# A change to a kernel

A Trainium2 kernel in Tile. Each change is traced through the code before it is run; then its result is given, and at the end why.

## The inputs

From the reference program:

~~~python
kernel_name = 'mk_recurrent_d1_jaxref_r8_0770d9'
_drawn_inputs = setup_inputs
def setup_inputs(seed: int=0):
    np.random.seed(seed)
    _w = jnp.asarray
    def _L0_attn_setup():
        import jax, jax.numpy as jnp
        import numpy as np
        K_FACTOR = 0.5
        key = jax.random.key(seed)
        k1, k2, k3, k4 = jax.random.split(key, 4)
        B, S, H, I = (1, 256, 512, 1376)
        x = jax.random.normal(k1, (B, S, H), dtype=jnp.float32)
        w_gate = jax.random.normal(k2, (I, H), dtype=jnp.float32) * 0.02
        w_up = jax.random.normal(k3, (I, H), dtype=jnp.float32) * 0.02
        w_down = jax.random.normal(k4, (H, I), dtype=jnp.float32) * 0.02
        return {'x': x, 'w_gate': w_gate, 'w_up': w_up, 'w_down': w_down}
    _L0_attn_in = _L0_attn_setup()
    def _L0_ffn_setup():
        import jax, jax.numpy as jnp
        import numpy as np
        DIM = 512
        INTER = 128
        E = 16
        GROUPS = 4
        LIM = 2
        K = 2
        SHARED_INTER = 2 * INTER
        SCALE = 1.0
        key = jax.random.key(seed)
        ks = jax.random.split(key, 16)
        def n(k, shape, s=0.02):
            return jax.random.normal(k, shape, jnp.float32) * s
        return {'x': jax.random.normal(ks[0], (1, 256, DIM), jnp.float32), 'router_w': n(ks[1], (DIM, E)), 'router_b': n(ks[2], (E,)), 'router_bias': n(ks[3], (E,), 1.0), 'ew1': n(ks[4], (E, DIM, INTER)), 'eb1': n(ks[5], (E, INTER)), 'ew2': n(ks[6], (E, DIM, INTER)), 'eb2': n(ks[7], (E, INTER)), 'ew3': n(ks[8], (E, INTER, DIM)), 'eb3': n(ks[9], (E, DIM)), 'sw1': n(ks[10], (DIM, SHARED_INTER)), 'sb1': n(ks[11], (SHARED_INTER,)), 'sw2': n(ks[12], (DIM, SHARED_INTER)), 'sb2': n(ks[13], (SHARED_INTER,)), 'sw3': n(ks[14], (SHARED_INTER, DIM)), 'sb3': n(ks[15], (DIM,))}
    _L0_ffn_in = _L0_ffn_setup()
    _d = {'L0_attn_x': _L0_attn_in['x'], 'L0_attn_w_gate': _L0_attn_in['w_gate'], 'L0_attn_w_up': _L0_attn_in['w_up'], 'L0_attn_w_down': _L0_attn_in['w_down'], 'L0_ffn_router_w': _L0_ffn_in['router_w'], 'L0_ffn_router_b': _L0_ffn_in['router_b'], 'L0_ffn_router_bias': _L0_ffn_in['router_bias'], 'L0_ffn_ew1': _L0_ffn_in['ew1'], 'L0_ffn_eb1': _L0_ffn_in['eb1'], 'L0_ffn_ew2': _L0_ffn_in['ew2'], 'L0_ffn_eb2': _L0_ffn_in['eb2'], 'L0_ffn_ew3': _L0_ffn_in['ew3'], 'L0_ffn_eb3': _L0_ffn_in['eb3'], 'L0_ffn_sw1': _L0_ffn_in['sw1'], 'L0_ffn_sb1': _L0_ffn_in['sb1'], 'L0_ffn_sw2': _L0_ffn_in['sw2'], 'L0_ffn_sb2': _L0_ffn_in['sb2'], 'L0_ffn_sw3': _L0_ffn_in['sw3'], 'L0_ffn_sb3': _L0_ffn_in['sb3']}
    _x0 = _d['L0_attn_x']
    _d['L0_attn_x'] = jax.random.normal(jax.random.fold_in(jax.random.key(seed), 1), (4, 256, 512), dtype=_x0.dtype)
    del _x0
    return _d
def setup_inputs(seed=0):
    import zlib
    import numpy as np
    out = dict(_drawn_inputs(seed))
    spreads = {}
    factors = {}
    for name, (base, spread) in spreads.items():
        noise = np.random.default_rng([zlib.crc32(name.encode()), seed]).standard_normal(out[name].shape)
        drawn = base * np.exp(spread * noise) if base else spread * noise
        out[name] = jnp.asarray(drawn.astype(out[name].dtype))
    for name, factor in factors.items():
        out[name] = (out[name] * factor).astype(out[name].dtype)
    return out
~~~

## The kernel

This version passes the check below. Parts that the changes do not touch are left out, as marked.

~~~python
from contextlib import ExitStack
import concourse.bass as bass
import concourse.tile as tile
from concourse import mybir
from concourse.bass import ts
from concourse.masks import make_identity
from concourse._compat import with_exitstack
F32 = mybir.dt.float32
F16 = mybir.dt.float16
BF16 = mybir.dt.bfloat16
I32 = mybir.dt.int32
AF = mybir.ActivationFunctionType
ALU = mybir.AluOpType
AX = mybir.AxisListType
PSUM = bass.MemoryType.PSUM
DRAM = bass.MemoryType.DRAM
P = 128
H = 512
HC = H // P
I = 1376
IC = (I + P - 1) // P
K_DROP = I // 2
N_TOK = 1024
HALF = 512
TPH = HALF // P
E = 16
NG = 4
EPG = E // NG
NCH = E + 2
# ... lines 30 to 37 stand in the diff
    wg: bass.AP,
    wu: bass.AP,
    wd: bass.AP,
    wexp: bass.AP,
    bcols: bass.AP,
    b3: bass.AP,
    rw: bass.AP,
    rb: bass.AP,
    rbias: bass.AP,
    out: bass.AP,
):
    nc = tc.nc
    const = ctx.enter_context(tc.tile_pool(name="const", bufs=1))
    big = ctx.enter_context(tc.tile_pool(name="big", bufs=1))
    rows = ctx.enter_context(tc.tile_pool(name="rows", bufs=1))
    work = ctx.enter_context(tc.tile_pool(name="work", bufs=2))
    small = ctx.enter_context(tc.tile_pool(name="small", bufs=2))
    route = ctx.enter_context(tc.tile_pool(name="route", bufs=1))
    dram = ctx.enter_context(tc.tile_pool(name="dram", bufs=2, space=DRAM))
    ps = ctx.enter_context(tc.tile_pool(name="ps", bufs=4, space=PSUM))
    ps_y = ctx.enter_context(tc.tile_pool(name="ps_y", bufs=4, space=PSUM))
    def psum(name):
        return ps.tile([P, 512], F32, tag="mm", name=name)
    NT = N_TOK // P
    x_sb = big.tile([P, NT, H], F32, tag="x", name="x_sb")
    for t in range(NT):
        nc.sync.dma_start(x_sb[:, t, :], x[ts(t, P), :])
    wg_sb = big.tile([P, HC, I], F32, tag="wg", name="wg_sb")
    for c in range(HC):
        nc.sync.dma_start(wg_sb[:, c, :], wg[ts(c, P), :])
    rw_sb = const.tile([P, HC, E], F32, tag="rw", name="rw_sb")
    nc.gpsimd.dma_start(rw_sb, rw)
    rb_sb = const.tile([P, E], F32, tag="rb", name="rb_sb")
    nc.gpsimd.dma_start(rb_sb, rb.partition_broadcast(P))
    rbias_sb = const.tile([P, E], F32, tag="rbias", name="rbias_sb")
    nc.gpsimd.dma_start(rbias_sb, rbias.partition_broadcast(P))
    bcols_sb = const.tile([P, 2 * NCH], F32, tag="bcols", name="bcols_sb")
    nc.gpsimd.dma_start(bcols_sb, bcols)
    b3_sb = const.tile([E + 1, H], F32, tag="b3", name="b3_sb")
    nc.gpsimd.dma_start(b3_sb, b3)
    wu_sb = big.tile([P, HC, I], F32, tag="wu", name="wu_sb")
    wd_sb = big.tile([P, IC, H], F32, tag="wd", name="wd_sb")
    def load_down_weights():
        for c in range(HC):
            nc.gpsimd.dma_start(wu_sb[:, c, :], wu[ts(c, P), :])
        full = I // P
        nc.gpsimd.dma_start(
            wd_sb[:, :full, :], wd[: full * P, :].rearrange("(c p) h -> p c h", p=P)
        )
        nc.gpsimd.dma_start(wd_sb[: I - full * P, full, :], wd[full * P :, :])
    ident = const.tile([P, P], F32, tag="ident", name="ident")
    make_identity(nc, ident)
    eps_sb = const.tile([P, 1], F32, tag="eps", name="eps_sb")
    nc.vector.memset(eps_sb, EPS)
    order = const.tile([P, E], F32, tag="order", name="order")
    nc.gpsimd.iota(
        order, [[-1, E]], base=E, channel_multiplier=0, allow_small_or_imprecise_dtypes=True
    )
    ones = const.tile([P, I], BF16, tag="ones", name="ones")
    nc.gpsimd.memset(ones, 1.0)
    xnT = big.tile([P, HC, N_TOK], F32, tag="xnT", name="xnT")
    mv = const.tile([P, NT, 2], F32, tag="mv", name="mv")
    rstd = const.tile([P, NT], F32, tag="rstd", name="rstd")
    def layernorm(half):
        t0 = half * TPH
        for t in range(t0, t0 + TPH):
            st = small.tile([P, 6], F32, tag="st", name=f"st{t}")
            nc.vector.bn_stats(st, x_sb[:, t, :])
# ... lines 106 to 108 left out
        ve = small.tile([P, TPH], F32, tag="ve", name=f"ve{half}")
        nc.vector.tensor_single_scalar(ve, var, EPS, ALU.add)
        sd = small.tile([P, TPH], F32, tag="sd", name=f"sd{half}")
        nc.scalar.activation(sd, var, AF.Sqrt, bias=eps_sb)
# ... lines 113 to 119 left out
        for t in range(t0, t0 + TPH):
            xn = work.tile([P, H], F32, tag="h", name=f"xn{t}", bufs=3)
# ... lines 122 to 124 left out
            pt = psum(f"pt{t}")
# ... lines 126 to 128 left out
    def bc(ap, n):
        return ap.unsqueeze(2).to_broadcast([P, TPH, n])
    def top2(v, n, tag):
        w = order[:, E - n :].unsqueeze(1).to_broadcast([P, TPH, n])
        marks = []
        for step in range(2):
            m = route.tile([P, TPH], F32, tag="tm", name=f"tm{tag}{step}")
            nc.vector.tensor_reduce(m, v, AX.X, ALU.max)
            pr = route.tile([P, TPH, n], F32, tag=f"pr{n}", name=f"pr{tag}{step}")
            nc.vector.tensor_tensor(pr, v, bc(m, n), ALU.is_equal)
            nc.vector.tensor_tensor(pr, pr, w, ALU.mult)
            f = route.tile([P, TPH], F32, tag="tf", name=f"tf{tag}{step}")
            nc.vector.tensor_reduce(f, pr, AX.X, ALU.max)
            oh = route.tile([P, TPH, n], F32, tag=f"oh{n}_{step}", name=f"oh{tag}{step}")
            nc.vector.tensor_tensor(oh, pr, bc(f, n), ALU.is_equal)
            marks.append(oh)
            if step == 0:
                v2 = route.tile([P, TPH, n], F32, tag=f"v2{n}", name=f"v2{tag}")
                nc.vector.scalar_tensor_tensor(v2, oh, NEG, v, ALU.mult, ALU.add)
                v = v2
        both = route.tile([P, TPH, n], F32, tag=f"both{n}", name=f"both{tag}")
        nc.vector.tensor_add(both, marks[0], marks[1])
        return both
    def router(half):
        t0 = half * TPH
# ... lines 154 to 164 left out
        lg = route.tile([P, TPH, E], F32, tag="lg", name=f"lg{half}")
# ... lines 166 to 168 left out
        mx = route.tile([P, TPH], F32, tag="mx", name=f"mx{half}")
        nc.vector.tensor_reduce(mx, lg, AX.X, ALU.max)
        nc.vector.tensor_tensor(lg, lg, bc(mx, E), ALU.subtract)
        sc = route.tile([P, TPH, E], F32, tag="sc", name=f"sc{half}")
        nc.scalar.activation(sc, lg, AF.Exp)
        sm = route.tile([P, TPH], F32, tag="sm", name=f"sm{half}")
# ... lines 175 to 180 left out
        gm = route.tile([P, TPH, NG], F32, tag="gm", name=f"gm{half}")
# ... lines 182 to 184 left out
        keep = top2(gm, NG, f"g{half}")
        nc.vector.tensor_scalar(keep, keep, -1.0, -NEG, ALU.add, ALU.mult)
        mk = route.tile([P, TPH, E], F32, tag="mk", name=f"mk{half}")
# ... lines 188 to 193 left out
        gate = top2(mk, E, f"e{half}")
# ... lines 195 to 207 left out
        for lo, n in COLS:
# ... lines 209 to 223 left out
        def __init__(self, tiles, on_act, name):
            self.tiles, self.on_act, self.name = tiles, on_act, name
            self.cand = small.tile([P, len(tiles)], I32, tag=f"cand{on_act}", name=f"cand{name}")
            nc.vector.memset(self.cand.bitcast(F32), 2.0)
            self.bit = 30
# ... lines 229 to 263 left out
        def finish(self):
            while self.bit >= 0:
                self.step()
            n = len(self.tiles)
            if self.on_act:
                one = small.tile([P, n], I32, tag="one", name=f"one{self.name}")
                nc.vector.memset(one, 1)
                nxt = small.tile([P, n], I32, tag="nxt", name=f"nxt{self.name}")
                nc.vector.tensor_tensor(nxt, self.cand, one, ALU.add)
                cnt = small.tile([P, n], F32, tag="cntx", name=f"cntx{self.name}")
                for i in range(n):
                    self.count(i, cnt[:, i : i + 1], nxt.bitcast(F32)[:, i : i + 1])
                up = small.tile([P, n], I32, tag="up", name=f"up{self.name}")
                nc.vector.tensor_single_scalar(up, cnt, float(K_DROP - 1), ALU.is_le)
                nc.vector.tensor_tensor(self.cand, self.cand, up, ALU.add)
            return self.cand.bitcast(F32)
    def drop_smallest(t, s, a, thr):
        junk = work.tile([P, I], BF16, tag="junk_d", name=f"jl{t}", bufs=1)
        below = small.tile([P, 1], F32, tag="below", name=f"below{t}")
        nc.vector.tensor_scalar(junk, a, thr, None, ALU.is_lt, ALU.add, accum_out=below)
# ... lines 284 to 292 left out
        w = work.tile([P, 3 * H], F32, tag="wexp", name=f"wexp{half}_{e}")
        nc.sync.dma_start(w, wexp[e])
        return w
    def moe(half, gT, gd, each):
        cols = slice(half * HALF, (half + 1) * HALF)
        y = []
        for j in range(TPH):
            py = ps_y.tile([P, H], F32, tag="y", name=f"py{half}_{j}")
            nc.tensor.matmul(py, gT[:, ts(j, P)], b3_sb, start=True, stop=False)
            y.append(py)
        def up(e):
            w = load_expert(half, e)
            gb = None
            if e < E:
                gb = work.tile([P, HALF], F32, tag="gb", name=f"gb{half}_{e}", bufs=3)
                nc.sync.dma_start(gb, gd[e].partition_broadcast(P))
            pa, pb = psum(f"pa{half}_{e}"), psum(f"pb{half}_{e}")
            for k, pk in enumerate((pa, pb)):
                for c in range(HC):
                    nc.tensor.matmul(
                        pk,
                        w[:, k * H + c * P : k * H + (c + 1) * P],
                        xnT[:, c, cols],
                        start=(c == 0),
                        stop=(c == HC - 1),
                    )
            h = work.tile([P, HALF], F32, tag="h", name=f"h{half}_{e}", bufs=3)
            nc.scalar.activation(h, pa, AF.Silu, bias=bcols_sb[:, e : e + 1])
            nc.vector.scalar_tensor_tensor(
                h, pb, bcols_sb[:, NCH + e : NCH + e + 1], h, ALU.add, ALU.mult
            )
            if gb is not None:
                nc.gpsimd.tensor_tensor(h, h, gb, ALU.mult)
            return w, h
# ... lines 327 to 340 left out
        for j in range(TPH):
            gj = work.tile([P, H], F32, tag="g", name=f"g{half}_{j}", bufs=TPH)
            nc.scalar.activation(gj, y[j], AF.Silu)
            g.append(gj)
        return g
    def up_down(t, s, g):
        for lo, n in COLS:
            pu = psum(f"pu{t}_{lo}")
            for c in range(HC):
                nc.tensor.matmul(
                    pu[:, :n],
                    xnT[:, c, ts(t, P)],
                    wu_sb[:, c, lo : lo + n],
                    start=(c == 0),
                    stop=(c == HC - 1),
                )
            nc.vector.tensor_mul(s[:, lo : lo + n], s[:, lo : lo + n], pu[:, :n])
        sT = work.tile([P, IC, P], F32, tag="sT", name=f"sT{t}", bufs=1)
        for c0 in range(0, IC, 4):
            n = min(4, IC - c0)
            pt = psum(f"ps{t}_{c0}")
            for c in range(c0, c0 + n):
                w = min(P, I - c * P)
                nc.tensor.transpose(pt[:w, ts(c - c0, P)], s[:, c * P : c * P + w], ident)
            full = min(n, I // P - c0)
            nc.scalar.copy(
                sT[:, c0 : c0 + full, :],
                pt[:, : full * P].rearrange("p (c n) -> p c n", c=full),
            )
            if full < n:
                w = I - (c0 + full) * P
                nc.scalar.copy(sT[:w, c0 + full, :], pt[:w, ts(full, P)])
        po = psum(f"po{t}")
        for c in range(IC):
            w = min(P, I - c * P)
            nc.tensor.matmul(
                po, sT[:w, c, :], wd_sb[:w, c, :], start=(c == 0), stop=(c == IC - 1)
            )
        nc.vector.tensor_mul(g, po, g)
        nc.gpsimd.tensor_tensor(g, g, x_sb[:, t, :], ALU.add)
        nc.sync.dma_start(out[ts(t, P), :], g)
    for half in range(2):
        layernorm(half)
    load_down_weights()
    routed = [router(half) for half in range(2)]
    S, A = {}, {}
    def half_moe(half):
        t0 = half * TPH
        searches = [
            Search([A[t0], A[t0 + 1]], False, f"d{half}"),
            Search([A[t0 + 2], A[t0 + 3]], True, f"a{half}"),
        ]
        def each(e):
            if e < E:
                for _ in range(2):
                    for q in searches:
                        q.step()
            elif e == E:
                for i, q in enumerate(searches):
                    thr = q.finish()
                    for k in range(2):
                        t = t0 + 2 * i + k
                        drop_smallest(t, S[t], A[t], thr[:, k : k + 1])
        return moe(half, *routed[half], each)
    for t in range(TPH):
        S[t], A[t] = gate_proj(t)
    g0 = half_moe(0)
    for j in range(TPH):
        up_down(j, S[j], g0[j])
        S[TPH + j], A[TPH + j] = gate_proj(TPH + j)
# ... lines 411 to 416 stand in the diff
    def experts(routed, shared):
        sh = shared.reshape(H, 2, P).transpose(1, 0, 2)
        w = np.concatenate([routed, sh], 0)
        return w.reshape(NCH, HC, P, P).transpose(0, 2, 1, 3).reshape(NCH, P, H)
    w3 = np.concatenate([a["L0_ffn_ew3"], a["L0_ffn_sw3"].reshape(2, P, H)], 0)
    wexp = np.concatenate(
        [
            experts(a["L0_ffn_ew1"], a["L0_ffn_sw1"]),
            experts(a["L0_ffn_ew2"], a["L0_ffn_sw2"]),
            w3,
        ],
        2,
    )
    bcols = np.concatenate(
        [
            a["L0_ffn_eb1"],
            a["L0_ffn_sb1"].reshape(2, P),
            a["L0_ffn_eb2"],
            a["L0_ffn_sb2"].reshape(2, P),
        ],
        0,
    ).T
    arrays = {
        "x": a["L0_attn_x"].reshape(N_TOK, H),
        "wg": a["L0_attn_w_gate"].T,
        "wu": a["L0_attn_w_up"].T,
        "wd": a["L0_attn_w_down"].T,
        "wexp": wexp,
        "bcols": bcols,
        "b3": np.concatenate([a["L0_ffn_eb3"], a["L0_ffn_sb3"][None]], 0),
        "rw": a["L0_ffn_router_w"].reshape(HC, P, E).transpose(1, 0, 2),
        "rb": a["L0_ffn_router_b"],
        "rbias": a["L0_ffn_router_bias"],
    }
    return {k: np.ascontiguousarray(v) for k, v in arrays.items()}
def kernel(**inputs):
    import concourse.bacc as _bacc
    import concourse.tile as _tile
    from concourse import mybir as _mybir
    from concourse.bass_utils import run_bass_kernel_spmd as _run
    nc = _bacc.Bacc("TRN2", target_bir_lowering=False, num_devices=1)
    arrays, args = {}, []
    for name, a in _layout(inputs).items():
        arrays[f"in_{name}_dram"] = a
        args.append(
            nc.dram_tensor(f"in_{name}_dram", a.shape, _mybir.dt.from_np(a.dtype), kind="ExternalInput").ap()
        )
    args.append(nc.dram_tensor("out_0_dram", (N_TOK, H), F32, kind="ExternalOutput").ap())
    with _tile.TileContext(nc) as tc:
        swiglu_topk_gated_by_moe_kernel(tc, *args)
    r = _run(nc, [arrays], core_ids=[0])
    return r.results[0]["out_0_dram"].reshape(inputs["L0_attn_x"].shape)
~~~

## The check

Each version is built for the chip and then run in the instruction-level simulator with its race detector on. The run must end, and the outputs must be finite and agree with the reference within bounds. A version can fail by a data race, a semaphore race, a deadlock, NaN or inf, wrong values, a read of memory that it has not written, or a refusal by the build. The simulator fills memory that was never written with NaN and refuses most reads of bytes that still belong to an earlier tile. Tile gives a tile its slot at its first write; tiles of one tag take their slots in the order in which the code first writes them, while other ready work may be reordered; a deadlock over slots is found when the kernel is built. The race detector takes semaphore waits and drains, with what follows from them, as order. Queue order serves between TensorE's matmuls and transposes, except in the row-tile case below; on another engine it does not order a compute instruction's write after an earlier compute instruction's read, whatever the distance. It also counts as data races, when nothing orders them, two engines on one PSUM bank and 32-partition quadrant, reads included; two matmuls from different row tiles of one tiling mode into one bank and quadrant; and two Pool instructions in which different Q7 cores both read or both write the same 16 partitions, the cores being counted from each operand's start partition. A wait on an engine's compute instruction covers its earlier compute instructions. Most reads of SBUF or PSUM bytes last written under another tensor's name are refused, padding included.

## Change 1, to the kernel above

~~~diff
--- before.py
+++ after.py
@@ -30,8 +30,22 @@
 EPS = 1e-5
 NEG = -3.0e38
 COLS = [(0, 512), (512, 512), (1024, I - 1024)]
+AIM = K_DROP + 3.5
+C0 = 0.78
+DENS = 0.6135
+NEAR = 3.6**2
+GAINS = (1.0, 1.0, 0.5, 0.5, 0.5)
+ROW_BUFS = 4
+X_BUFS = 4
+WA = 4 * N_TOK + 14 * P
+SLOTS = 2
+GW = I + E
+A11, A12, A21, A22, S1, S2, S4 = range(7)
+S3 = A21
+AT = {"m1": 0, "m6": 3, "m7": 4, "m5": 6, "c22": 7, "m2": 8, "m3": 9, "m4": 12, "done": 13}
+PERIOD = 7
 @with_exitstack
-def swiglu_topk_gated_by_moe_kernel(
+def general_path(
     ctx: ExitStack,
     tc: tile.TileContext,
     x: bass.AP,
@@ -411,6 +425,747 @@
     g1 = half_moe(1)
     for j in range(TPH):
         up_down(TPH + j, S[TPH + j], g1[j])
+@with_exitstack
+def quick_path(
+    ctx: ExitStack,
+    tc: tile.TileContext,
+    x: bass.AP,
+    wg: bass.AP,
+    wu: bass.AP,
+    wd: bass.AP,
+    wexp: bass.AP,
+    bcols: bass.AP,
+    b3: bass.AP,
+    rw: bass.AP,
+    rb: bass.AP,
+    rbias: bass.AP,
+    out: bass.AP,
+    flag: bass.AP,
+):
+    nc = tc.nc
+    NT = N_TOK // P
+    NP = NT // 2
+    const = ctx.enter_context(tc.tile_pool(name="const", bufs=1))
+    big = ctx.enter_context(tc.tile_pool(name="big", bufs=1))
+    rows = ctx.enter_context(tc.tile_pool(name="rows", bufs=1))
+    work = ctx.enter_context(tc.tile_pool(name="work", bufs=2))
+    small = ctx.enter_context(tc.tile_pool(name="small", bufs=2))
+    route = ctx.enter_context(tc.tile_pool(name="route", bufs=1))
+    ps = ctx.enter_context(tc.tile_pool(name="ps", bufs=8, space=PSUM))
+    def psum(name):
+        return ps.tile([P, 512], F32, tag="mm", name=name)
+    ctx.enter_context(tc.manual_schedule())
+    def load_x(t, again=""):
+        xt = work.tile([P, H], F32, tag="x", name=f"x{again}{t}", bufs=X_BUFS)
+        nc.sync.dma_start(xt, x[ts(t, P), :])
+        return xt
+    wg_sb = big.tile([P, HC * GW], F32, tag="wA", name="wg_sb").rearrange("p (c n) -> p c n", c=HC)
+    wg_v = wg.rearrange("(c p) n -> p c n", p=P)
+    GQ = GW // 4
+    UQ = I // 4
+    def load_wg(q):
+        hi = min((q + 1) * GQ, I)
+        nc.sync.dma_start(wg_sb[:, :, q * GQ : hi], wg_v[:, :, q * GQ : hi])
+    X = {0: load_x(0)}
+    load_wg(0)
+    X[NP] = load_x(NP)
+    load_wg(2)
+    load_wg(1)
+    nc.sync.dma_start(wg_sb[:, :, I:], rw)
+    load_wg(3)
+    for t in (1, NP + 1):
+        X[t] = load_x(t)
+    zeros = work.tile([P, HALF], F32, tag="m", name="zeros")
+    nc.vector.memset(zeros, 0.0)
+    pw = psum("pw")
+    def warm(n):
+        nc.tensor.matmul(pw[:, :n], zeros[:, :P], zeros[:, :n], start=True, stop=True)
+    for n in (512, 512):
+        warm(n)
+    nc.scalar.activation(zeros[:, :1], zeros[:, :1], AF.Silu)
+    ident = const.tile([P, P], F32, tag="ident", name="ident")
+    make_identity(nc, ident)
+    rb_sb = const.tile([P, E], F32, tag="rb", name="rb_sb")
+    nc.gpsimd.dma_start(rb_sb, rb.partition_broadcast(P))
+    rbias_sb = const.tile([P, E], F32, tag="rbias", name="rbias_sb")
+    nc.gpsimd.dma_start(rbias_sb, rbias.partition_broadcast(P))
+    bcols_sb = const.tile([P, 2 * NCH], F32, tag="bcols", name="bcols_sb")
+    nc.gpsimd.dma_start(bcols_sb, bcols)
+    ones = const.tile([P, P], F32, tag="ones", name="ones")
+    nc.gpsimd.memset(ones, 1.0)
+    def iota(n, step, base, mult, name):
+        v = const.tile([P, n], F32, tag=name, name=name)
+        nc.gpsimd.iota(
+            v, [[step, n]], base=base, channel_multiplier=mult, allow_small_or_imprecise_dtypes=True
+        )
+        return v
+    order = iota(E, -1, E, 0, "order")
+    iota8 = iota(8, 1, K_DROP, 0, "iota8")
+    rowid = iota(3, 1, 3 * P * E, 3, "rowid")
+    expid = iota(1, 0, E, 0, "expid")
+    xs = big.tile([P, 7, 2, HALF], F32, tag="xs", name="xs")
+    mv = const.tile([P, NP, 2, 2], F32, tag="mv", name="mv")
+    rstd = const.tile([P, NP, 2], F32, tag="rstd", name="rstd")
+    def stats(j, k):
+        st = small.tile([P, 6], F32, tag="st", name=f"st{j}_{k}")
+        nc.vector.bn_stats(st, X[j + NP * k])
+        nc.vector.bn_aggr(mv[:, j, k, :], st)
+    def scale(j, k, n):
+        r = rstd[:, j, k : k + n]
+        ve = small.tile([P, n], F32, tag="ve", name=f"ve{j}_{k}")
+        nc.vector.tensor_single_scalar(ve, mv[:, j, k : k + n, 1], EPS, ALU.add)
+        ri = r.bitcast(I32)
+        nc.vector.tensor_single_scalar(ri, ve.bitcast(I32), 1, ALU.logical_shift_right)
+        nc.vector.tensor_scalar(ri, ri, -1.0, float(0x5F3759DF), ALU.mult, ALU.add)
+        q = small.tile([P, n], F32, tag="q", name=f"q{j}_{k}")
+        for _ in range(3):
+            nc.vector.tensor_mul(q, r, r)
+            nc.vector.tensor_mul(q, q, ve)
+            nc.vector.tensor_scalar(q, q, -0.5, 1.5, ALU.mult, ALU.add)
+            nc.vector.tensor_mul(r, r, q)
+    def centred(j, k, scaled=True):
+        xn = work.tile([P, H], F32, tag="xn", name=f"xn{j + NP * k}")
+        mean = mv[:, j, k, 0:1]
+        if scaled:
+            nc.vector.tensor_scalar(
+                xn, X[j + NP * k], mean, rstd[:, j, k : k + 1], ALU.subtract, ALU.mult
+            )
+        else:
+            nc.vector.tensor_scalar(xn, X[j + NP * k], mean, None, ALU.subtract)
+        return xn
+    def turn(j, k, xn):
+        pt = psum(f"pt{j + NP * k}")
+        for c in range(HC):
+            nc.tensor.transpose(pt[:, ts(c, P)], xn[:, ts(c, P)], ident)
+        nc.scalar.copy(
+            xs[:, 2 * k : 2 * k + 2, :, ts(j, P)],
+            pt.rearrange("p (b c n) -> p b c n", b=2, c=2),
+        )
+    def sums(j):
+        def blk(b):
+            return xs[:, b, :, ts(j, P)]
+        nc.vector.tensor_add(blk(S1), blk(A21), blk(A22))
+        nc.vector.tensor_sub(blk(S2), blk(S1), blk(A11))
+        nc.vector.tensor_sub(blk(S3), blk(A11), blk(A21))
+        nc.vector.tensor_sub(blk(S4), blk(A12), blk(S2))
+    def weight_sums(eng, b11, b21, b12, b22, t1, t2, t4):
+        eng.tensor_sub(t1, b12, b11)
+        eng.tensor_sub(t2, b22, t1)
+        eng.tensor_sub(t4, b21, t2)
+        eng.tensor_sub(b12, b22, b12)
+    class Unit:
+        wide = HALF
+        def acc(self, which):
+            return psum(f"p{which}{self.name}")[:, : self.n]
+        def copy(self, which):
+            v = work.tile([P, HALF], F32, tag=which, name=f"{which}{self.name}")[:, : self.n]
+            nc.scalar.copy(v, self.al)
+            return v
+        def m1(self):
+            self.al = self.acc("al")
+            self.mm(self.al, A11, "b11", True)
+            self.m = self.copy("m")
+        def m6(self):
+            self.mm(self.al, S2, "t2", False)
+            self.u = self.copy("u")
+        def m7(self):
+            self.be = self.acc("be")
+            self.mm(self.be, S3, "b12", True)
+        def m5(self):
+            self.mm(self.al, S1, "t1", False)
+            self.v = self.copy("v")
+        def c22(self):
+            self.out22()
+        def m2(self):
+            self.de = self.acc("de")
+            self.mm(self.de, A12, "b21", True)
+            self.out11()
+        def m3(self):
+            self.mm(self.al, S4, "b22", False)
+            self.out12()
+        def m4(self):
+            self.mm(self.be, A22, "t4", False)
+            self.out21()
+        def done(self):
+            pass
+    def mul_acc(acc, terms, first):
+        for i, (a, b) in enumerate(terms):
+            nc.tensor.matmul(
+                acc, a, b, start=first and i == 0, stop=i == len(terms) - 1,
+                skip_group_check=not first,
+            )
+    def tsum(tag, n, name):
+        return big.tile([P, GW], F32, tag=tag, name=name)[:, : 2 * n].rearrange(
+            "p (c n) -> p c n", c=2
+        )
+    def blocks(w, n, names):
+        d = {"b11": w[:, 0:2, :n], "b21": w[:, 2:4, :n], "b12": w[:, 0:2, n:], "b22": w[:, 2:4, n:]}
+        for k in ("t1", "t2", "t4"):
+            d[k] = tsum(k, n, f"{k}{names}")
+        return d
+    KEYS = ("b11", "b21", "b12", "b22", "t1", "t2", "t4")
+    def sum_quarter(d, lo, n, eng):
+        weight_sums(eng, *(d[k][:, :, lo : lo + n] for k in KEYS))
+    lg = route.tile([P, NT, E], F32, tag="lg", name="lg")
+    asum = const.tile([P, NT], F32, tag="asum", name="asum")
+    S, A = {}, {}
+    for j in range(NP):
+        for k in range(2):
+            S[j + NP * k] = rows.tile([P, GW], F32, tag=f"s{j}_{k}", name=f"s{j}_{k}")
+    class Columns(Unit):
+        def __init__(self, name, d, j, q, n, half):
+            self.name, self.d, self.j, self.q, self.n = f"{name}{j}_{q}", d, j, q, n
+            self.top, self.bot = S[j], S[j + NP]
+            self.l, self.r = slice(q * n, (q + 1) * n), slice(half + q * n, half + (q + 1) * n)
+        def mm(self, acc, blk, key, first):
+            lo = self.q * self.n
+            mul_acc(
+                acc,
+                [
+                    (xs[:, blk, c, ts(self.j, P)], self.d[key][:, c, lo : lo + self.n])
+                    for c in range(2)
+                ],
+                first,
+            )
+    class Gate(Columns):
+        def out22(self):
+            nc.vector.tensor_tensor(self.bot[:, self.r], self.be, self.v, ALU.add)
+        def out11(self):
+            nc.vector.tensor_tensor(self.top[:, self.l], self.de, self.m, ALU.add)
+        def out12(self):
+            hi = min(self.r.stop, I)
+            n = hi - self.r.start
+            nc.scalar.activation(self.top[:, self.r.start : hi], self.al[:, :n], AF.Silu)
+            if hi == I:
+                nc.vector.tensor_tensor(lg[:, self.j, :], self.al[:, n:], rb_sb, ALU.add)
+        def out21(self):
+            nc.vector.tensor_tensor(self.bot[:, self.l], self.be, self.u, ALU.add)
+            if self.q:
+                nc.vector.tensor_tensor(lg[:, self.j + NP, :], self.bot[:, I:], rb_sb, ALU.add)
+        def done(self):
+            if self.q:
+                half = GW // 2
+                nc.scalar.activation(self.top[:, :half], self.top[:, :half], AF.Silu)
+                nc.scalar.activation(self.bot[:, :I], self.bot[:, :I], AF.Silu)
+    def gate_plain(t, q):
+        n, j, k = GQ, t % NP, t // NP
+        pz = psum(f"pz{t}_{q}")[:, :n]
+        mul_acc(
+            pz,
+            [
+                (xs[:, 2 * k + c // 2, c % 2, ts(j, P)], wg_sb[:, c, q * n : (q + 1) * n])
+                for c in range(HC)
+            ],
+            True,
+        )
+        hi = min((q + 1) * n, I)
+        w = hi - q * n
+        r = rstd[:, 0, 0:1] if t == 0 else 1.0
+        nc.scalar.activation(S[t][:, q * n : hi], pz[:, :w], AF.Silu, scale=r)
+        if hi == I:
+            if t == 0:
+                nc.vector.scalar_tensor_tensor(
+                    lg[:, t, :], pz[:, w:], r, rb_sb, ALU.mult, ALU.add
+                )
+            else:
+                nc.vector.tensor_tensor(lg[:, t, :], pz[:, w:], rb_sb, ALU.add)
+    bad = const.tile([P, NT + 1], F32, tag="bad", name="bad")
+    def absolute(j):
+        for k in range(2):
+            t = j + NP * k
+            A[t] = rows.tile([P, I], F32, tag="row", name=f"a{t}", bufs=ROW_BUFS)
+            nc.scalar.activation(
+                A[t], S[t][:, :I], AF.Abs, accum_out=asum[:, 2 * j + k : 2 * j + k + 1]
+            )
+            yield
+    def search(j):
+        n, t0 = 2, 2 * j
+        a = [A[j], A[j + NP]]
+        def col(name, m=n):
+            return small.tile([P, m], F32, tag=name, name=f"{name}{j}")
+        total = asum[:, t0 : t0 + n]
+        c = col("c")
+        nc.vector.tensor_single_scalar(c, total, C0 / I, ALU.mult)
+        slope = small.tile([P, len(GAINS), n], F32, tag="slope", name=f"slope{j}")
+        for k, gain in enumerate(GAINS):
+            nc.vector.tensor_single_scalar(
+                slope[:, k, :], total, -gain / (DENS * I * I), ALU.mult
+            )
+        yield
+        d, m = col("d"), col("m_")
+        for k in range(len(GAINS)):
+            junk = work.tile([P, I], BF16, tag="junk", name=f"ja{j}_{k}", bufs=1)
+            nc.scalar.activation(
+                junk, a[0], AF.Sign, bias=c[:, 0:1], scale=-1.0, accum_out=d[:, 0:1]
+            )
+            junk = rows.tile([P, I], F32, tag="w", name=f"jd{j}_{k}")
+            nc.vector.tensor_scalar(
+                junk, a[1], c[:, 1:2], None, ALU.is_lt, ALU.add, accum_out=d[:, 1:2]
+            )
+            yield
+            yield
+            nc.vector.tensor_scalar(d[:, 0:1], d[:, 0:1], 0.5, I / 2 - AIM, ALU.mult, ALU.add)
+            nc.vector.tensor_single_scalar(d[:, 1:2], d[:, 1:2], -AIM, ALU.add)
+            nc.vector.tensor_mul(m, d, d)
+            nc.vector.scalar_tensor_tensor(m, m, NEAR, slope[:, k, :], ALU.is_gt, ALU.mult)
+            nc.vector.tensor_mul(d, d, m)
+            nc.vector.tensor_add(c, c, d)
+            yield
+        cnt = col("cnt")
+        v = small.tile([P, n, 8], F32, tag="v", name=f"v8{j}")
+        for i in range(n):
+            junk = work.tile([P, I], BF16, tag="junk", name=f"jc{j}_{i}", bufs=1)
+            nc.scalar.activation(
+                junk, a[i], AF.Sign, bias=c[:, i : i + 1], scale=-1.0,
+                accum_out=cnt[:, i : i + 1],
+            )
+            w = rows.tile([P, I], F32, tag="w", name=f"w{j}_{i}")
+            nc.vector.scalar_tensor_tensor(
+                w, a[i], c[:, i : i + 1], a[i], ALU.is_lt, ALU.mult
+            )
+            yield
+            nc.vector.max(v[:, i, :], w)
+            yield
+        nc.vector.tensor_scalar(cnt, cnt, 0.5, I / 2, ALU.mult, ALU.add)
+        def b8(ap):
+            return ap.unsqueeze(2).to_broadcast([P, n, 8])
+        hit = small.tile([P, n, 8], F32, tag="hit", name=f"hit{j}")
+        nc.vector.tensor_tensor(
+            hit, iota8.unsqueeze(1).to_broadcast([P, n, 8]), b8(cnt), ALU.is_equal
+        )
+        nc.vector.tensor_mul(hit, hit, v)
+        thr = col("thr")
+        nc.vector.tensor_reduce(thr, hit, AX.X, ALU.add)
+        nc.vector.tensor_tensor(hit, v, b8(thr), ALU.is_gt)
+        over = col("over")
+        nc.vector.tensor_reduce(over, hit, AX.X, ALU.add)
+        nc.vector.scalar_tensor_tensor(over, over, float(K_DROP), cnt, ALU.add, ALU.is_equal)
+        nc.vector.scalar_tensor_tensor(over, thr, 0.0, over, ALU.is_gt, ALU.mult)
+        nc.vector.tensor_scalar(bad[:, t0 : t0 + n], over, -1.0, 1.0, ALU.mult, ALU.add)
+        yield
+        for i in range(n):
+            s = S[j + NP * i][:, :I]
+            nc.vector.scalar_tensor_tensor(
+                s, a[i], thr[:, i : i + 1], s, ALU.is_gt, ALU.mult
+            )
+            yield
+    def bc(ap, n):
+        return ap.unsqueeze(2).to_broadcast([P, NT, n])
+    def top2(v, n, tag):
+        w = order[:, E - n :].unsqueeze(1).to_broadcast([P, NT, n])
+        marks = []
+        for step in range(2):
+            m = route.tile([P, NT], F32, tag="tm", name=f"tm{tag}{step}")
+            nc.vector.tensor_reduce(m, v, AX.X, ALU.max)
+            yield
+            pr = route.tile([P, NT, n], F32, tag=f"pr{n}", name=f"pr{tag}{step}")
+            nc.vector.tensor_tensor(pr, v, bc(m, n), ALU.is_equal)
+            nc.vector.tensor_tensor(pr, pr, w, ALU.mult)
+            f = route.tile([P, NT], F32, tag="tf", name=f"tf{tag}{step}")
+            nc.vector.tensor_reduce(f, pr, AX.X, ALU.max)
+            oh = route.tile([P, NT, n], F32, tag=f"oh{n}_{step}", name=f"oh{tag}{step}")
+            nc.vector.tensor_tensor(oh, pr, bc(f, n), ALU.is_equal)
+            marks.append(oh)
+            yield
+            if step == 0:
+                v2 = route.tile([P, NT, n], F32, tag="lg" if n == E else f"v2{n}", name=f"v2{tag}")
+                nc.vector.scalar_tensor_tensor(v2, oh, NEG, v, ALU.mult, ALU.add)
+                v = v2
+        both = route.tile([P, NT, n], F32, tag=f"both{n}", name=f"both{tag}")
+        nc.vector.tensor_add(both, marks[0], marks[1])
+        return both
+    def scores():
+        mx = route.tile([P, NT], F32, tag="mx", name="mx")
+        nc.vector.tensor_reduce(mx, lg, AX.X, ALU.max)
+        nc.vector.tensor_tensor(lg, lg, bc(mx, E), ALU.subtract)
+        sc = route.tile([P, NT, E], F32, tag="sc", name="sc")
+        nc.scalar.activation(sc, lg, AF.Exp)
+        yield
+        yield
+        sm = route.tile([P, NT], F32, tag="sm", name="sm")
+        nc.vector.tensor_reduce(sm, sc, AX.X, ALU.add)
+        nc.vector.reciprocal(sm, sm)
+        nc.vector.tensor_tensor(sc, sc, bc(sm, E), ALU.mult)
+        nc.vector.tensor_tensor(
+            sc, sc, rbias_sb.unsqueeze(1).to_broadcast([P, NT, E]), ALU.add
+        )
+        return sc
+    slots, mix, routed_w = [], [], []
+    def fetch(part, table, index):
+        nc.gpsimd.indirect_dma_start(
+            out=part, out_offset=None, in_=table,
+            in_offset=bass.IndirectOffsetOnAxis(ap=index, axis=0),
+        )
+    w_rows = wexp.rearrange("e p (k h) -> (e p k) h", k=3)
+    def routing():
+        sc = yield from scores()
+        yield
+        gm = route.tile([P, NT, NG], F32, tag="gm", name="gm")
+        nc.vector.tensor_reduce(
+            gm, sc.rearrange("p t (g e) -> p t g e", g=NG), AX.X, ALU.max
+        )
+        keep = yield from top2(gm, NG, "g")
+        nc.vector.tensor_scalar(keep, keep, -1.0, -NEG, ALU.add, ALU.mult)
+        mk = route.tile([P, NT, E], F32, tag="mk", name="mk")
+        nc.vector.tensor_tensor(
+            mk.rearrange("p t (g e) -> p (t g) e", g=NG),
+            sc.rearrange("p t (g e) -> p (t g) e", g=NG),
+            keep.rearrange("p t g -> p (t g)").unsqueeze(2).to_broadcast([P, NT * NG, EPG]),
+            ALU.add,
+        )
+        yield
+        both = yield from top2(mk, E, "e")
+        for _ in range(3):
+            yield
+        pc = psum("pc")
+        nc.tensor.matmul(
+            pc[:, : NT * E], ones, both.rearrange("p t e -> p (t e)"), start=True, stop=True
+        )
+        yield
+        yield
+        use = route.tile([P, E], F32, tag="use", name="use")
+        nc.vector.tensor_reduce(
+            use, pc[:, : NT * E].rearrange("p (t e) -> p e t", t=NT), AX.X, ALU.add
+        )
+        nc.vector.scalar_tensor_tensor(use, use, 0.0, order, ALU.is_gt, ALU.mult)
+        first = route.tile([P, 8], F32, tag="first", name="first")
+        nc.vector.max(first, use)
+        nc.vector.tensor_single_scalar(
+            bad[:, NT : NT + 1], first[:, SLOTS : SLOTS + 1], 0.0, ALU.is_gt
+        )
+        back = route.tile([P, SLOTS], F32, tag="back", name="back")
+        nc.vector.tensor_single_scalar(back, first[:, :SLOTS], -3.0 * P, ALU.mult)
+        wrow = route.tile([P, SLOTS, 3], I32, tag="wrow", name="wrow")
+        for j in range(SLOTS):
+            nc.vector.tensor_scalar(wrow[:, j, :], rowid, back[:, j : j + 1], None, ALU.add)
+        grow = route.tile([P, SLOTS], I32, tag="grow", name="grow")
+        nc.vector.tensor_scalar(
+            grow, first[:, :SLOTS], -1.0, expid[:, 0:1], ALU.mult, ALU.add
+        )
+        for j in range(SLOTS):
+            w = w12(f"r{j}")
+            for k in range(2):
+                fetch(w[:, ts(k, H)], w_rows, wrow[:, j, k : k + 1])
+            routed_w.append(w)
+        for j in range(SLOTS):
+            b3r = work.tile([P, H], F32, tag="xn", name=f"b3r{j}")
+            fetch(b3r, b3, grow[:, j : j + 1])
+            b = route.tile([P, 2], F32, tag=f"bs{j}", name=f"bs{j}")
+            gs = route.tile([P, NT], F32, tag=f"gs{j}", name=f"gs{j}")
+            slots.append((wrow[:, j, 2:3], b))
+            mix.append((gs, b3r))
+        yield
+        gates = both
+        nc.vector.tensor_mul(gates, both, sc)
+        for j in range(SLOTS):
+            mark = route.tile([P, E], F32, tag="mark", name=f"mark{j}")
+            nc.vector.tensor_scalar(mark, use, first[:, j : j + 1], None, ALU.is_equal)
+            for k in range(2):
+                tmp = route.tile([P, E], F32, tag="btmp", name=f"btmp{j}{k}")
+                nc.vector.scalar_tensor_tensor(
+                    tmp, bcols_sb[:, k * NCH : k * NCH + E], 1.0, mark, ALU.mult, ALU.mult,
+                    accum_out=slots[j][1][:, k : k + 1],
+                )
+            pick = route.tile([P, NT, E], F32, tag="mk", name=f"pick{j}")
+            nc.vector.tensor_tensor(
+                pick, gates, mark.unsqueeze(1).to_broadcast([P, NT, E]), ALU.mult
+            )
+            nc.vector.tensor_reduce(mix[j][0], pick, AX.X, ALU.add)
+            yield
+    class Up(Columns):
+        def times(self, s, acc, part):
+            nc.vector.tensor_tensor(part, acc, part, ALU.add)
+            nc.gpsimd.tensor_tensor(s, s, part, ALU.mult)
+        def out22(self):
+            self.times(self.bot[:, self.r], self.be, self.v)
+        def out11(self):
+            self.times(self.top[:, self.l], self.de, self.m)
+        def out12(self):
+            s = self.top[:, self.r]
+            nc.vector.tensor_mul(s, s, self.al)
+        def out21(self):
+            self.times(self.bot[:, self.l], self.be, self.u)
+    class Expert(Unit):
+        n = HALF
+        def __init__(self, name, w, b1, b2, i):
+            self.name, self.b1, self.b2, self.i = name, b1, b2, i
+            at = {"b12": 0, "b22": 1, "b11": 2, "b21": 3, "t1": 4, "t2": 5, "t4": 6}
+            self.d = {
+                k: w[:, 2 * P * i : 2 * P * (i + 1)].rearrange("p (c n) -> p c n", c=2)
+                for k, i in at.items()
+            }
+        def prepare(self):
+            weight_sums(nc.vector, *(self.d[k] for k in KEYS))
+        def mm(self, acc, blk, key, first):
+            mul_acc(acc, [(self.d[key][:, c, :], xs[:, blk, c, :]) for c in range(2)], first)
+        def out22(self):
+            self.ht, self.hb = hid[self.i][:, :HALF], hid[self.i][:, HALF:]
+            nc.vector.tensor_tensor(self.v, self.be, self.v, ALU.add)
+            nc.scalar.activation(self.hb, self.v, AF.Silu, bias=self.b1)
+        def out11(self):
+            nc.vector.scalar_tensor_tensor(self.m, self.de, self.b2, self.m, ALU.add, ALU.add)
+        def out12(self):
+            nc.scalar.activation(self.ht, self.al, AF.Silu, bias=self.b1)
+            nc.vector.tensor_mul(self.ht, self.ht, self.m)
+        def out21(self):
+            nc.vector.scalar_tensor_tensor(self.u, self.be, self.b2, self.u, ALU.add, ALU.add)
+            nc.vector.tensor_mul(self.hb, self.hb, self.u)
+    def experts_out(t, g, ex):
+        def down_expert(name, which):
+            py = psum(f"py{name}{t}")
+            mul_acc(py, [(h[:, ts(t, P)], w) for w, h in which], True)
+            return py
+        acc = b3s[0]
+        for gs, b3r in mix:
+            nc.vector.scalar_tensor_tensor(g, b3r, gs[:, t : t + 1], acc, ALU.mult, ALU.add)
+            acc = g
+        py = down_expert("s", ex[:2])
+        nc.vector.tensor_add(g, g, py)
+        yield
+        for j, (gs, b3r) in enumerate(mix):
+            py = down_expert(f"r{j}", ex[2 + j : 3 + j])
+            nc.vector.scalar_tensor_tensor(g, py, gs[:, t : t + 1], g, ALU.mult, ALU.add)
+            yield
+        nc.scalar.activation(g, g, AF.Silu)
+    def turn_product(t, sT):
+        s = S[t]
+        for c0 in range(0, IC, 4):
+            n = min(4, IC - c0)
+            pt = psum(f"ps{t}_{c0}")
+            for c in range(c0, c0 + n):
+                w = min(P, I - c * P)
+                nc.tensor.transpose(pt[:w, ts(c - c0, P)], s[:, c * P : c * P + w], ident)
+            full = min(n, I // P - c0)
+            nc.scalar.copy(
+                sT[:, c0 : c0 + full, :],
+                pt[:, : full * P].rearrange("p (c n) -> p c n", c=full),
+            )
+            if full < n:
+                w = I - (c0 + full) * P
+                nc.scalar.copy(sT[:w, c0 + full, :], pt[:w, ts(full, P)])
+    def finish(t, g, sT, xt, pieces=1):
+        for k in range(pieces):
+            cols = ts(k, H // pieces)
+            po = psum(f"po{t}_{k}")[:, : H // pieces]
+            terms = []
+            for c in range(IC):
+                w = min(P, I - c * P)
+                terms.append((sT[:w, c, :], wd_sb[:w, c, cols]))
+            mul_acc(po, terms, True)
+            nc.vector.tensor_mul(g[:, cols], po, g[:, cols])
+            add = nc.gpsimd if pieces == 1 else nc.vector
+            add.tensor_tensor(g[:, cols], g[:, cols], xt[:, cols], ALU.add)
+            nc.sync.dma_start(out[ts(t, P), cols], g[:, cols])
+    class Filler:
+        def __init__(self):
+            self.jobs, self.credit = [], 0.0
+        def one(self):
+            while self.jobs:
+                try:
+                    next(self.jobs[0])
+                    return
+                except StopIteration:
+                    self.jobs.pop(0)
+        def draw(self, share):
+            self.credit += share
+            while self.credit >= 1:
+                self.credit -= 1
+                self.one()
+        def rest(self):
+            while self.jobs:
+                self.one()
+    V, G = nc.vector, nc.gpsimd
+    filler = Filler()
+    dg = blocks(wg_sb, GW // 2, "g")
+    stats(0, 0)
+    turn(0, 0, centred(0, 0, scaled=False))
+    warm(256)
+    scale(0, 0, 1)
+    gate_plain(0, 0)
+    stats(0, 1)
+    scale(0, 1, 1)
+    x4n = centred(0, 1)
+    gate_plain(0, 2)
+    turn(0, 1, x4n)
+    x0n = centred(0, 0)
+    X[2] = load_x(2)
+    X[NP + 2] = load_x(NP + 2)
+    def w12(name):
+        return big.tile([P, 7 * 2 * P], F32, tag="w12", name=f"w12_{name}", bufs=2)
+    shared_w = [w12("s0"), w12("s1")]
+    for i in range(2):
+        nc.sync.dma_start(shared_w[i][:, : 2 * H], wexp[E + i, :, : 2 * H])
+    wu_sb = big.tile([P, IC * H], F32, tag="wB", name="wu_sb")[:, : HC * I].rearrange(
+        "p (c n) -> p c n", c=HC
+    )
+    for c in range(HC):
+        nc.sync.dma_start(wu_sb[:, c, :], wu[ts(c, P), :])
+    gate_plain(NP, 0)
+    q0 = [dg[k][:, :, :GQ] for k in KEYS]
+    q1 = [dg[k][:, :, GQ:] for k in KEYS]
+    gate_plain(0, 1)
+    gate_plain(NP, 2)
+    weight_sums(V, *q0)
+    gate_plain(0, 3)
+    turn(0, 0, x0n)
+    stats(1, 0)
+    stats(1, 1)
+    scale(1, 0, 2)
+    xa, xb = centred(1, 0), centred(1, 1)
+    gate_plain(NP, 1)
+    turn(1, 0, xa)
+    turn(1, 1, xb)
+    gate_plain(NP, 3)
+    weight_sums(G, *q1)
+    sums(1)
+    sums(0)
+    for t in (3, NP + 3):
+        X[t] = load_x(t)
+    shared = []
+    for i in range(2):
+        e = E + i
+        b1, b2 = bcols_sb[:, e : e + 1], bcols_sb[:, NCH + e : NCH + e + 1]
+        shared.append(Expert(f"s{i}", shared_w[i], b1, b2, i))
+    routed, hid, w3, b3s, du = [], [], [], [], {}
+    def make_routed(i):
+        b = slots[i][1]
+        routed.append(Expert(f"r{i}", routed_w[i], b[:, 0:1], b[:, 1:2], 2 + i))
+        routed[i].prepare()
+    def gate(j, q):
+        return 0.35, lambda: Gate("g", dg, j, q, GQ, GW // 2)
+    def up(j, q):
+        return 0.9, lambda: Up("u", du, j, q, UQ, I // 2)
+    plan = [gate(j, q) for j in range(1, NP) for q in range(2)]
+    g_end = PERIOD * len(plan)
+    plan += [(1.0, lambda: shared[0]), (1.0, lambda: shared[1])]
+    plan += [up(j, q) for j in range(2) for q in range(2)]
+    r_at = PERIOD * len(plan)
+    plan += [(1.0, lambda: routed[0]), (1.0, lambda: routed[1])]
+    plan += [up(j, q) for j in range(2, NP) for q in range(2)]
+    end = PERIOD * len(plan)
+    hooks = {}
+    def at(slot, fn, *args):
+        hooks.setdefault(slot, []).append((fn, args))
+    def bring(j, slot):
+        got = {}
+        at(slot, stats, j, 0)
+        at(slot + 1, stats, j, 1)
+        at(slot + 2, scale, j, 0, 2)
+        for k in range(2):
+            at(slot + 4 + k, lambda k=k: got.update({k: centred(j, k)}))
+            at(slot + 6 + k, lambda k=k: turn(j, k, got[k]))
+        at(slot + 8, sums, j)
+    bring(2, 2)
+    bring(3, 16)
+    at(g_end - 4, shared[0].prepare)
+    at(g_end + 2, shared[1].prepare)
+    def after_gate():
+        moe = big.tile([P, HC * GW], F32, tag="wA", name="moe")
+        hid.extend(moe[:, ts(i, N_TOK)] for i in range(4))
+        for i in range(2):
+            w3.append(moe[:, 4 * N_TOK + i * H : 4 * N_TOK + (i + 1) * H])
+            nc.sync.dma_start(w3[i], wexp[E + i, :, 2 * H :])
+        du.update(blocks(wu_sb, I // 2, "u"))
+        for q in range(2):
+            sum_quarter(du, q * UQ, UQ, G)
+    at(g_end + 6, after_gate)
+    way = Filler()
+    at(g_end + 6, way.jobs.append, routing())
+    at(r_at - 5, way.rest)
+    at(r_at - 4, make_routed, 0)
+    at(r_at + 2, make_routed, 1)
+    def fetch_w3():
+        w = w12("w3")
+        for i in range(SLOTS):
+            w3.append(w[:, ts(i, H)])
+            fetch(w3[2 + i], w_rows, slots[i][0])
+        b3s.append(w[:, 2 * H : 3 * H])
+        nc.sync.dma_start(b3s[0], b3[E].partition_broadcast(P))
+    at(r_at + 13, fetch_w3)
+    tiles = [j + NP * k for j in range(NP) for k in range(2)]
+    place, y, again = [], {}, {}
+    ahead = 4
+    def begin_y():
+        for k in ("t1", "t2", "t4"):
+            w = big.tile([P, GW], F32, tag=k, name=f"{k}y")
+            place.extend([w[:, :H], w[:, GW // 2 : GW // 2 + H]])
+    def experts(i):
+        t = tiles[i]
+        y[t] = place[i % len(place)]
+        yield from experts_out(t, y[t], list(zip(w3, hid)))
+    at(end - 20, lambda: [again.update({t: load_x(t, "r")}) for t in tiles[:3]])
+    filler.jobs += [absolute(0), search(0), absolute(1), search(1), absolute(2), absolute(3)]
+    lines = {}
+    for slot in range(end + AT["done"] - PERIOD + 1):
+        if slot % PERIOD == 0 and slot < end:
+            share, make = plan[slot // PERIOD]
+            lines[slot] = make()
+        for begun, unit in list(lines.items()):
+            for part, k in AT.items():
+                if begun + k == slot:
+                    getattr(unit, part)()
+        for fn, args in hooks.get(slot, []):
+            fn(*args)
+        if slot == r_at + PERIOD:
+            filler.jobs += [search(2), search(3)]
+        way.one()
+        filler.draw(share)
+    begin_y()
+    wd_sb = big.tile([P, IC * H], F32, tag="wB", name="wd_sb").rearrange("p (c n) -> p c n", c=IC)
+    full = I // P
+    for c0, c1 in ((0, 4), (4, 8), (8, full)):
+        nc.sync.dma_start(
+            wd_sb[:, c0:c1, :], wd[c0 * P : c1 * P, :].rearrange("(c p) h -> p c h", p=P)
+        )
+    nc.sync.dma_start(wd_sb[: I - full * P, full, :], wd[full * P :, :])
+    flat = big.tile([P, 7, 2, HALF], F32, tag="xs", name="sT").rearrange("p b c n -> p (b c n)")
+    sT = [
+        flat[:, i * IC * P : (i + 1) * IC * P].rearrange("p (c n) -> p c n", c=IC)
+        for i in range(5)
+    ]
+    for i in range(ahead):
+        for _ in experts(i):
+            filler.one()
+    turn_product(tiles[0], sT[0])
+    for i, t in enumerate(tiles):
+        if i + 1 < NT:
+            turn_product(tiles[i + 1], sT[(i + 1) % len(sT)])
+        if i + 3 < NT:
+            again[tiles[i + 3]] = load_x(tiles[i + 3], "r")
+        finish(t, y[t], sT[i % len(sT)], again[t], pieces=2 if i == NT - 1 else 1)
+        if i + ahead < NT:
+            for _ in experts(i + ahead):
+                filler.draw(2)
+        if i == NT - 3:
+            filler.rest()
+            worst = small.tile([P, 1], F32, tag="worst", name="worst")
+            nc.vector.tensor_reduce(worst, bad, AX.X, ALU.add)
+            pf = psum("pf")
+            nc.tensor.matmul(pf[:1, :1], worst, ones[:, 0:1], start=True, stop=True)
+            nc.vector.tensor_single_scalar(flag[:1, :], pf[:1, :1], 0.0, ALU.is_gt)
+def swiglu_topk_gated_by_moe_kernel(
+    tc: tile.TileContext,
+    x: bass.AP,
+    wg: bass.AP,
+    wu: bass.AP,
+    wd: bass.AP,
+    wexp: bass.AP,
+    bcols: bass.AP,
+    b3: bass.AP,
+    rw: bass.AP,
+    rb: bass.AP,
+    rbias: bass.AP,
+    out: bass.AP,
+):
+    nc = tc.nc
+    args = (x, wg, wu, wd, wexp, bcols, b3, rw, rb, rbias, out)
+    with ExitStack() as keep:
+        pool = keep.enter_context(tc.tile_pool(name="flag", bufs=1))
+        flag = pool.tile([P, 1], I32, tag="flag", name="flag")
+        quick_path(tc, *args, flag)
+        v = nc.values_load(flag[0:1, 0:1], min_val=0, max_val=1)
+        with tc.If(v > 0):
+            general_path(tc, *args)
 def _layout(inputs):
     import numpy as np
     a = {k: np.asarray(v) for k, v in inputs.items()}
~~~

### Trace

1. Hunks in order.
- Constants: `GW = I + E` = 1392, block indices with `S3 = A21`, the `AT` table, `PERIOD = 7`. `WA` is not used by the printed code.
- The old kernel becomes `general_path`, its body unchanged.
- `quick_path` is new. It has its own pools, eight PSUM buffers of tag `mm`, `manual_schedule`, a Winograd-style product, an iterated threshold search and two gathered experts.
- The new entry keeps a `flag` tile, runs `quick_path`, loads the flag and runs `general_path` under `tc.If(v > 0)`.

2. SBUF of `quick_path`, bytes per partition, padded to 32.
- const: 512+64+64+160+512+64+32+32+32+64+32+32+64 = 1664.
- big: wA 22272, xs 28672, t1/t2/t4 16704, w12 14336, wB 22528 = 104512.
- rows: eight S tiles 44544, row 22016, w 5504 = 72064.
- work: x 8192, m/u/v 12288, xn 4096, junk 2752 = 27328.
- small: ten tags of 32 and three of 64, twice = 1024.
- route: seven of 512, six of 128, small ones 576 = 4928.
- flag 32.

The total is 211552. The Trainium skill's SBUF page gives about 208 KiB usable, so about 1,200 remain. The PSUM pool is exactly 8 banks. The general pools open after these close; part of their row allocations is left out, so only the added 32 bytes can be stated.

3. Is the algebra right? `al` = M1, then M1+M6 (`u`), then +M5 (`v`), then +S4·B22. `be` = S3·(B22−B12), later +A22·t4 with t4 = B21−t2.
- C22 = be+v, read at offset 7, before `m4` changes `be` at 12.
- C11 = de+m, C12 = al, C21 = be+u. With t1 = B12−B11 and t2 = B22−t1 these are the correct four blocks, and `b12` is overwritten last.
- `sums` writes S3 over A21 after S1 has used A21. Nothing later asks for plain A21.

4. Do the accumulations survive the readings between them? Each accumulator is a separate bank. The first product sets `start`, and later ones use `start=False` over the same columns. The PSUM page says VectorE and ScalarE do not change the written bits, so they stay set and the additions occur. Tile's bank dependencies order copy against matmul.

5. Direct gate, tokens 0 and 4. Unscaled x0 is turned into blocks 0 and 1, and `gate_plain(0, q)` applies `scale=r`. The scaled turn follows `gate_plain(0, 3)`. `weight_sums(V, *q0)` overwrites b12 columns 696..1043, quarter 2, after both quarter-2 products. `weight_sums(G, *q1)` follows both quarter-3 products. `sums(0)` comes after `gate_plain(NP, 3)`. Every early reader has its original data.

6. Gate edges. For q=1, `r` = 1044..1392 and `hi` = 1376, so 332 columns go to the activation and 16 to `lg`. `out21` reads `bot[:, 1376:]`, which `out22` wrote at offset 7. Top columns 1376.. stay unwritten and unread. `done` covers top 0..695 and bottom 0..1375, each column activated once.

7. Rotating slots under the fixed order.
- `m` lives offsets 0..8, `u` 3..12, with period 7: two at once, two buffers.
- About four accumulators are live plus turns and `pc`, below eight.
- `x`: tiles 2 and 6 are loaded after `x4n` and `x0n` consume 4 and 0; tiles 3 and 7 after `xa`, `xb`. Reloads at slot 106 find all four free.
- `xn`: the last turn is at slot 16+7 = 23. `b3r0` and `b3r1` then use both buffers.

8. Could a w12 gather precede the last use of shared weights in program order? Routing starts at slot 48. Yields: scores 2, one more, group top2 4, one, expert top2 4, three, two: 17. The gather runs in the 18th resume, slot 65. Shared units begin at 42 and 49, so the last `m4` is at 61. The order is safe by four slots. `w12("w3")` is taken at 97; routed[0] begins at 84 and ends reading at 96. Here the margin is one slot, and it still precedes.

9. wA becomes `moe` at slot 48. The last gate starts at 35, with `b22` read at 44 and `t4` at 47. `hid` is first used by shared[0] `out22` at 49, after the hook. Sizes: 4·1024+2·512 = 5120 ≤ 5568. `lg` receives its last logits at 47, before routing begins. The second `lg`-tag tile follows the last `lg` reader, the `Exp`.

10. Filler. `search` has 1+15+4+1+2 = 23 yields. `absolute(1)` is draws 26 and 27, near slot 53, after gate `done` at 20. Up(1) first changes S[1] at 77. `absolute(2)` is draws 51 and 52, near slot 81, and Up(2) starts at 98. A[3] reuses A[1]'s buffer after `search(1)` ends. Masking and the up product commute. Searches 2 and 3 need 46 draws; slots 91..132 give about 38 and the first four expert tiles 12, so S[3] and S[7] are masked before their turns at i=5 and i=6.

11. Threshold. 0.5·Σsign(c−a)+688 counts values below c. `iota8` starts at 688, so the hit picks the 688th smallest from the eight largest below c. Equality or a missed count leaves `bad` at 1. Every column 0..8 is written before `worst`, including the third-expert test. A failed search is sent to the general path and is not passed as an answer.

12. Routed indices: 6144−384·(16−e)+3p+k = 384e+3p+k, in bounds and matching `(e p k) h`. The expert blocks name ew1 as the right column and ew2 as the left, matching `Silu` on C12/C22 with b1 and b2 on C11/C21. How the general path forms gates from `sc` is left out; the printed use of `both * sc` cannot be compared.

13. Tail. `begin_y` starts after the loop; the last Up begins at 119 and `m4` is at 131. `sT` needs 7040 of 7168. Six `place` slots: tile 6's experts follow `finish` of tile 2, after slot 0's output was issued, and the dependency covers the transfer. wd uses 96 rows in the last chunk on both operands.

14. Operand legality. No Pool instruction names PSUM, and each VectorE operation has at most one PSUM tensor. The inverse-root seed is rounded in fp32 integer arithmetic, but three Newton steps absorb that. Pool operands all start at partition 0, so the cores stay on their own partitions.

15. Weighing: no certain fault is found. The riskiest new access is the w12 reuse by `fetch_w3`, closed by `at(r_at + 13, fetch_w3)` against `"m4": 12`. Remaining doubt lies in the thin SBUF margin, the unseen general lines and the conditional. The forecast is a pass.

Verdict before the run: it passes the check (chance of passing: 83 in 100).

### Result

The version passed the check.

## Why change 1 passed

A near version read memory that it had not written, or went out of bounds:

~~~text
RuntimeError: Attempt to read data for sbuf tensor rstd_125 (id: 24) accessed memory that's uninitialized
~~~

From that version to this one:

~~~diff
--- before.py
+++ after.py
@@ -981,6 +981,6 @@
     turn(0, 0, centred(0, 0, scaled=False))
     warm(256)
+    scale(0, 0, 1)
     gate_plain(0, 0)
-    scale(0, 0, 1)
     stats(0, 1)
     scale(0, 1, 1)
~~~

`gate_plain(0, 0)` is the place where the near version broke. The first tile is turned before its `rstd` exists (only its mean is subtracted), by `turn(0, 0, centred(0, 0, scaled=False))`, so the normalisation is owed at evacuation: `r = rstd[:, 0, 0:1] if t == 0 else 1.0`, then `scale=r` in the Silu activation. `scale(0, 0, 1)` is the writer of that column of `rstd`, through `ri`, a bitcast of `r`. Here it stands before `gate_plain(0, 0)`. The data for it is also ready, since `stats(0, 0)` fills `mv[:, 0, 0, :]` earlier still.

The near version had the same two calls in the other order. Its message, a read of uninitialised memory in `rstd_125`, names the tensor of the moved writer; the activation of `gate_plain(0, 0)` is the one reader that then comes before it. A read coded before any write has no producer to depend on, so no wait could repair it. The deciding rule comes from the message and the check: written code order fixes which write a read sees, and most reads of a never-written byte are refused.

The other tight places hold by count: the gather at slot 65 follows the last shared product at 61, and `fetch_w3` at 97 follows routed[0]'s `m4` at 96.

On a chip. No chip run of this version is shown, and a pass in the simulator leaves that open.

The trace in hindsight. The forecast was right. Steps 7 to 10 decided it, by the slot counts for w12, wA and the filler. Recounting the SBUF bytes (211552, about 1,200 left), the 17 yields, the 23 yields of `search`, the draws and the 7040 of 7168 gives the same values. Two details are off by one slot, and no conclusion rests on them. In step 10, Up(1) changes S[5] at 77 through `out22`, and S[1] itself first at 78 through `out11`. In step 7, an expert's `m` is read until offset 9, in `out12`, and two buffers still suffice. Step 5 is incomplete: it saw that `gate_plain(0, q)` "applies `scale=r`", yet asked only about overwritten weights and blocks, not who writes `rstd[:, 0, 0:1]` first, which is the near version's fault. Step 12 left the gate formula open because general-path lines are left out; the pass settles that the output agrees for the tested inputs. It also settles that the build accepts the space and the conditional. Whether the general path ran in the check is not shown.

To carry over. When a normalisation factor is moved from the input to the evacuation of a product, find the first instruction that reads the factor and check that its writer stands earlier in the code, especially under a manual schedule.
